# A change to a kernel

A Trainium2 kernel in raw Bass. Each change is traced through the code before it is run; then its result is given, and at the end why.

## The inputs

The reference program's inputs, by name, type and shape:

~~~text
x: float32 [8, 256, 256]
condB_tauraws: float32 [8]
cond_256: float32 [8, 64]
condB_bn2: float32 [8]
cond_1024: float32 [8, 256]
itok_B_0_2: int32 [8]
itok_B_0_6: int32 [8]
itok_B_0_63: int32 [8]
L0_cond_tau_ctx: float32 []
L0_cond_Wg: float32 [256, 512]
L0_cond_bg: float32 [256]
L0_cond_Wn1: float32 [64, 256]
L0_cond_bn1: float32 [64]
L0_cond_Wsoma: float32 [256, 256]
L0_cond_bsoma: float32 [256]
L0_cond_Wtemp: float32 [256, 256]
L0_cond_btemp: float32 [256]
L0_cond_Wout: float32 [256, 256]
L0_cond_gamma: float32 [256]
L0_cond_beta: float32 [256]
L0_attn_in_proj_w: float32 [256, 1056]
L0_attn_conv_k: float32 [4, 1, 1056]
L0_attn_conv_b: float32 [1056]
L0_attn_theta: float32 [1, 1, 32, 16, 1]
L0_attn_decay_slopes: float32 [28]
L0_attn_anchor_slopes: float32 [4]
L0_attn_score_scale: float32 [32]
L0_attn_deriv_logits: float32 [3]
L0_attn_W_re: float32 [16, 16]
L0_attn_W_im: float32 [16, 16]
L0_attn_norm_scale: float32 [32]
L0_attn_out_proj_w: float32 [512, 256]
L0_cond2_W1: float32 [256, 64]
L0_cond2_b1: float32 [64]
L0_cond2_v: float32 [64]
L0_ffn_gate_w: float32 [256, 8]
L0_ffn_ew1: float32 [8, 256, 512]
L0_ffn_ew2: float32 [8, 256, 512]
L0_ffn_ew3: float32 [8, 512, 256]
L0_ffn_sw1: float32 [256, 512]
L0_ffn_sw2: float32 [256, 512]
L0_ffn_sw3: float32 [512, 256]
L1_cond_down_w: float32 [8, 256, 128]
L1_cond_down_b: float32 [8, 128]
L1_cond_up_w: float32 [8, 128, 256]
L1_cond_up_b: float32 [8, 256]
L1_cond_ln_g: float32 [8, 256]
L1_cond_ln_b: float32 [8, 256]
L1_attn_wq: float32 [256, 256]
L1_attn_wk: float32 [256, 256]
L1_attn_wv: float32 [256, 256]
L1_attn_wo: float32 [256, 256]
L1_attn_gq: float32 [256]
L1_attn_gk: float32 [256]
L1_attn_gv: float32 [256]
L1_attn_go: float32 [256]
L1_cond2_W: float32 [64, 256, 256]
L1_cond2_b: float32 [64, 256]
L1_ffn_weight: float32 [256, 256]
L1_ffn_bias: float32 [256]
~~~

## The kernel

This version passes the check below. Parts that the changes do not touch are left out, as marked.

~~~python
from contextlib import ExitStack
import concourse.bass as bass
import numpy as np
from concourse import mybir
F32 = mybir.dt.float32
BF16 = mybir.dt.bfloat16
F16 = mybir.dt.float16
I32 = mybir.dt.int32
ACT = mybir.ActivationFunctionType
ALU = mybir.AluOpType
AX = mybir.AxisListType
P = 128
B, S, D = 8, 256, 256
BT = 2
T = BT * S
TILES = B // BT
NS = T // P
DC = D // P
ND = 8
HID = 64
HEADS_B, HD_B = 32, 16
INNER = HEADS_B * HD_B
IC = INNER // P
C_IN = 2 * INNER + HEADS_B
TAPS = 4
NE, FF = 8, 512
EXPERTS = NE + 1
FC = FF // P
BLOCKS = TILES * NS
SLOTS = 2 * BLOCKS + NE
SLOT_PAIRS = SLOTS // 2
NH, HD = 16, 16
MAGIC = 12582912.0
TWO_PI = 6.283185307179586
TWO_PI_HI = 6.28125
TWO_PI_LO = TWO_PI - TWO_PI_HI
PI_SAFE = 3.1415925
NEG = -1e30
VEC_COLS = [("tau", 1 + ND), ("deriv", 3), ("bg", DC), ("btemp", DC), ("bsoma", DC), ("gamma", DC), ("beta", DC),
# ... lines 40 to 42 left out
VEC = {}
# ... lines 44 to 47 left out
NVEC = _at
WEIGHTS = {
# ... lines 50 to 53 left out
CONSTS = {
# ... lines 55 to 58 left out
EARLY = ["ident", "ones", "w_n1", "w_soma", "w_g", "w_n2", "dist", "w_temp", "w_out"]
MID = ["w_in", "head_sel", "head_sum", "w_re", "w_im", "w_proj", "w_1", "v_col", "pool_count", "w_route",
       "expert_no"]
N_EARLY, N_MID = len(EARLY) + 1, len(MID) + 1
DVE_MAXIMA, DVE_SLOPES, DVE_SUMS = 4, 23, 44
SLOT_STEPS, ORDER_STEPS = 20, 24
CHAIN = {"dve_1": 326, "act_1": 64, "dve_3": 212, "act_3": 98}
PAIRS = TILES // 2
class Signal:
    def __init__(self, sem, per_tile, before):
        self.sem, self.per_tile, self.before, self.given = sem, per_tile, before, 0
    def at(self, t, k, u=None):
        if u is None:
            return t * self.per_tile + (self.before + k)
        return t * (2 * self.per_tile) + (self.before + 2 * (k - 1) + u + 1)
def adaln_attention_ffn(nc, dram, out):
    with ExitStack() as ctx:
        def sb(name, shape, dt=F32):
            return ctx.enter_context(nc.sbuf_tensor(name, shape, dt))
        signals = []
        def signal(name, per_tile=1, before=0):
            signals.append((name, Signal(ctx.enter_context(nc.semaphore(name)), per_tile, before)))
            return signals[-1][1]
        def further(last, n, per_tile):
            signals.append((signals[0][0], Signal(last.sem, per_tile, last.before + n * last.per_tile)))
            return signals[-1][1]
        w = {n: sb(n, [p, *shape]) for n, (p, shape) in (WEIGHTS | CONSTS).items()}
        vecs = sb("vecs", [P, NVEC])
        def col(name, k=0, p=P):
            at = VEC[name][0] + k
            return vecs[0:p, at:at + 1]
        expert_w = sb("expert_w", [P, EXPERTS, 2 * DC * FF + FC * D])
        def up_weight(which, c, m):
            at = (which * DC + c) * FF + m * P
            return expert_w[:, 0, at:at + P]
        def down_weight(m, c):
            at = 2 * DC * FF + m * D + c * P
            return expert_w[:, 0, at:at + P]
        def routed_weight(e, at, n):
            return expert_w[:, bass.ds(e, 1), at:at + n].rearrange("p e n -> p (e n)")
# ... lines 99 to 121 left out
        UNITS = 22
        arena_a = sb("arena", [P, UNITS * T])
        spare = expert_w[:, :, :].rearrange("p e n -> p (e n)")
        EXPERT = 2 * DC * FF + FC * D
# ... lines 126 to 128 left out
                def unit(a, n=1, p=P):
                    return arena[0:p, a * T:(a + n) * T]
                def chunks(a, n, units=None):
                    return unit(a, units or n).rearrange("p (c n) -> p c n", c=n)
                def rows(a, n=2):
                    return unit(a, n).rearrange("p (s d) -> p s d", s=NS)
# ... lines 135 to 176 left out
                def part(at, n, pattern, **sizes):
                    return own[:, at:at + n].rearrange(pattern, **sizes)
# ... lines 179 to 185 left out
            def sm(self, at, n, p=P):
                return self.small[0:p, at:at + n]
            def bank(self, k, n=1, p=P):
                b = self.bank0 + k
                return psum[0:p, b, :] if n == 1 else psum[0:p, b:b + n, :]
            def bank_b(self, k, n):
                return psum_b[:, self.bank0 + k:self.bank0 + k + n, 0:T]
            def token_banks(self, k):
                return self.bank(k, 2).rearrange("p a (k d) -> p (a k) d", k=2)
        zpads = [sb("zpad_a", [P, 2, BT, TAPS - 1 + S]), sb("zpad_b", [P, 2, BT, TAPS - 1 + S])]
        psum = ctx.enter_context(nc.psum_tensor("psum", [P, 8, T], F32))
        psum_b = psum[:, :, :].rearrange("p a n -> p (a n)").bitcast(BF16).rearrange("p (a n) -> p a n", a=8)
        streams = [Stream(0, arena_a), Stream(1, arena_b)]
        A = streams[0]
# ... lines 200 to 215 left out
        x1_dram = nc.dram_tensor("x1_scratch", (TILES, P, DC, T), F32).ap()
        pooled_dram = nc.dram_tensor("pooled_scratch", (TILES, P, DC, T), F32).ap()
        rows_dram = nc.dram_tensor("rows_scratch", (TILES, P, NS, D), F32).ap()
        slot_in_dram = nc.dram_tensor("slot_in_scratch", (SLOTS, P, D), F32).ap()
        slot_out_dram = nc.dram_tensor("slot_out_scratch", (SLOTS, P, D), F32).ap()
        x2_dram = nc.dram_tensor("x2_scratch", (TILES, P, DC, T), F32).ap()
# ... lines 222 to 340 left out
        NG = 12 * BT
# ... lines 342 to 359 left out
        v_ready = signal("v_ready")
        pe_logits = signal("pe_logits", NG)
        row_max = signal("row_max", NG)
        probs_ready = signal("probs_ready", NG)
        pe_probs_t = signal("pe_probs_t", NG)
        probs_t = signal("probs_t", NG)
        pe_heads = signal("pe_heads", NG)
        heads_ready = signal("heads_ready", 2 * BT)
        pe_o = signal("pe_o")
# ... lines 369 to 375 left out
            def __init__(self, n):
                self.b, k = divmod(n, 12)
                self.s = 2 * self.b + (k >= 4)
                r = k % 4
                self.heads = [r, r + 4, r + 8, r + 12] if k < 4 else [r, r + 4] if k < 8 else [r + 8, r + 12]
                self.width = P if k < 4 else S
                self.first, self.last = k in (0, 4), k in (3, 11)
        def group(n):
            return Group(n)
        def period(sig):
            return sig.per_tile if sig in once else 2 * sig.per_tile
# ... lines 387 to 391 left out
            def load(name, dst, sig):
                sp.dma_start(dst, dram[name]).then_inc(sig.sem, 16)
            def fetch(dst, src, t, sig):
                sp.dma_start(dst, src[bass.ds(t, 1)].rearrange("a p c n -> (a p) c n")).then_inc(sig.sem, 16)
            def keep(dst, t, src, sig):
                sp.dma_start(dst[bass.ds(t, 1)].rearrange("a p c n -> (a p) c n"), src).then_inc(sig.sem, 16)
# ... lines 398 to 422 left out
            def shared_in(t):
                u = t % 2
                fetch(pooled_in[u], pooled_dram, t, ffn_in[u])
                fetch(x1_in[u], x1_dram, t, ffn_in[u])
                fetch(rows_in[u], rows_dram, t, rows_got[u])
# ... lines 428 to 467 left out
                        def own(dst, name, pattern, to=None):
                            src = dram[name][bass.ds(who, 1)].rearrange(pattern)
                            sp.dma_start(dst, src if to is None else src.broadcast_to(to)).then_inc(own_in[u].sem, 16)
# ... lines 471 to 517 left out
        def _(act):
            a = nc.scalar.activation
            def setup(ins):
                setup_act.given += 1
                ins.then_inc(setup_act.sem, 1)
                act.wait_ge(setup_act.sem, setup_act.given)
# ... lines 524 to 533 left out
            def step(t, ins, sig=None):
                sig = sig or chain
                sig.given += 1
                ins.then_inc(sig.sem, 1)
                act.wait_ge(sig.sem, t * period(sig) + (sig.before + sig.given))
# ... lines 539 to 566 left out
            def z_out(t, s, bank, which, chunk, copied, p=P):
                step(t, a(s.conv[which][0:p, :], s.bank(bank, p=p), ACT.Identity,
                          bias=col("conv_b", chunk, p), scale=col("conv_k", TAPS * chunk + TAPS - 1, p)))
                step(t, a(s.zpad[0:p, which, :, TAPS - 1:], s.bank(bank, p=p).rearrange("p (b n) -> p b n", b=BT),
                          ACT.Copy), copied)
# ... lines 572 to 637 left out
            def shared_expert(t):
                for n in range(2 * FC):
                    act.wait_ge(pe_up.sem, pe_up.at(t, n + 1))
                    step(t, a(act_h[n % 2], psum[:, 3 + n % 2, :], ACT.Tanh, scale=0.5), h_tanh)
            def slot_tanh_of(i, k):
                q = k % 2
                act.wait_ge(pe_slot_h.sem, pe_slot_h.at(i, k + 1))
                a(slot_h[q], psum[:, q, :], ACT.Tanh, scale=0.5).then_inc(slot_tanh.sem, 1)
            def slot_out_of(i, k):
                q = k % 2
                act.wait_ge(pe_slot_g_t.sem, pe_slot_g_t.at(i, k + 1))
                a(slot_g_t[q], psum[:, 4, :].rearrange("p (c n) -> p c n", c=FC), ACT.Copy).then_inc(slot_g_t_ready.sem, 1)
                act.wait_ge(pe_slot_out.sem, pe_slot_out.at(i, k + 1))
                act.wait_ge(slot_stored[q].sem, slot_stored[q].at(i, 0))
                a(slot_out[:, q, :], psum[:, 6, 0:D], ACT.Copy).then_inc(slot_out_ready.sem, 1)
                act.wait_ge(slot_out_ready.sem, slot_out_ready.at(i, k + 1))
                act.dma_start(slot_out_dram[bass.ds(i * 2 + k, 1)].rearrange("a p d -> (a p) d"), slot_out[:, q, :]) \
                    .then_inc(slot_stored[q].sem, 16)
            def adapter(t):
                for u, s in enumerate(streams):
                    act.wait_ge(pe_bottle.sem, pe_bottle.at(t, 1, u))
                    for b in range(BT):
                        step(t, a(s.bottle[:, b * S:(b + 1) * S], s.bank(0)[:, b * S:(b + 1) * S], ACT.Relu,
                                  bias=s.adapt_bd[:, b:b + 1]), bottle_ready if b else None)
                for u, s in enumerate(streams):
                    act.wait_ge(adapt_stats.sem, adapt_stats.at(t, 1, u))
                    step(t, a(s.sm(0, NS), s.stat_var, ACT.Sqrt, bias=col("eps5")), adapt_std)
            def mean_square(t, s, rows, scratch, done):
                for k in range(NS):
                    step(t, a(scratch[:, k, :], rows[:, k, :], ACT.Square, accum_out=s.sm(200 + k, 1)))
                step(t, a(s.sm(204, NS), s.sm(200, NS), ACT.Sqrt, bias=col("eps6"), scale=1.0 / D), done)
            def attention(t):
# ... lines 670 to 683 left out
                def probs_out(n, u, s):
                    g = group(n)
                    act.wait_ge(row_max.sem, row_max.at(t, n + 1, u))
                    if n >= 2:
                        act.wait_ge(pe_probs_t.sem, pe_probs_t.at(t, n - 1, u))
                    for j, head in enumerate(g.heads):
                        cols = slice(j * g.width, (j + 1) * g.width)
                        step(t, a(s.probs[n % 2][:, cols], s.bank(n % 2)[:, cols], ACT.Exp,
                                  bias=s.sm(320 + g.s * NH + head, 1), scale=s.sm(216 + g.s, 1),
                                  accum_out=s.sm(384 + g.s * NH + head, 1)), probs_ready if j == len(g.heads) - 1 else None)
                for n in range(NG):
                    for u, s in enumerate(streams):
                        probs_out(n, u, s)
# ... lines 697 to 704 left out
            def last_ffn(t):
                for u, s in enumerate(streams):
                    act.wait_ge(pe_f8.sem, pe_f8.at(t, 1, u))
                    step(t, a(s.half_t, s.bank(2, 2), ACT.Copy), half_ready)
# ... lines 709 to 728 left out
        def _(dve):
            v = nc.vector
            def setup(ins):
                setup_dve.given += 1
                ins.then_inc(setup_dve.sem, 1)
                dve.wait_ge(setup_dve.sem, setup_dve.given)
            def round_to_even(dst, src):
                return v.tensor_scalar(dst, src, MAGIC, MAGIC, ALU.add, ALU.subtract)
# ... lines 737 to 807 left out
            def float8_values(run, val, tmp, dst):
                run(v.tensor_scalar(val, val, 448.0, -448.0, ALU.min, ALU.max))
                run(v.tensor_scalar(tmp.bitcast(I32), val.bitcast(I32), 0x7F800000, None, ALU.bitwise_and))
                run(v.tensor_scalar(tmp, tmp, 2.0 ** -6, 1.5 * 2.0 ** 20, ALU.max, ALU.mult))
                run(v.tensor_tensor(val, val, tmp, ALU.add))
                run(v.tensor_tensor(dst, val, tmp, ALU.subtract))
            float8_values(setup, raw_f8, f8_tmp, f8_w[:, :, :].rearrange("p c d -> p (c d)"))
            chain = dve_chain_1
            def step(t, ins, sig=None, wait=True):
                sig = sig or chain
                sig.given += 1
                ins.then_inc(sig.sem, 1)
                at = (sig.sem, t * period(sig) + (sig.before + sig.given))
                if wait:
                    dve.wait_ge(*at)
                return at
            def averages(t, dst, src, decay_col, last):
                for c in range(DC):
                    for b in range(BT):
                        tokens = slice(b * S, (b + 1) * S)
                        end = (c, b) == (DC - 1, BT - 1)
                        step(t, v.tensor_tensor_scan(dst[:, c, tokens], decay_col.broadcast_to([P, S]), src[:, c, tokens],
                                                     0.0, ALU.mult, ALU.add), last if end else None, wait=end)
            def row_stats(t, s, rows, last):
                for k in range(NS):
                    step(t, v.bn_stats(s.sm(32 + 6 * k, 6), rows[:, k, :]), wait=k == NS - 1)
                step(t, v.memset(s.sm(620, 1), 0.0), wait=False)
                for k in range(NS):
                    end = k == NS - 1
                    step(t, v.bn_aggr(s.sm(24 + 2 * k, 2), s.sm(32 + 6 * k, 6)), last if end else None, wait=end)
# ... lines 838 to 870 left out
            def tap(t, s, which, chunk, p, j, last):
                acc = s.conv[which][0:p, :].rearrange("p (b n) -> p b n", b=BT)
                return step(t, v.scalar_tensor_tensor(acc, s.zpad[0:p, which, :, j:j + S],
                                                      col("conv_k", TAPS * chunk + j, p), acc, ALU.mult, ALU.add),
                            last if j == TAPS - 2 else None, wait=False)
# ... lines 876 to 904 left out
                def convolutions(c):
                    for u, s in enumerate(streams):
                        done = [None, None]
                        dve.wait_ge(val_copied.sem, val_copied.at(t, c + 1, u))
                        for j in range(TAPS - 1):
                            for which, chunk, last in ((0, c, val_ready), (1, IC + c, gconv_ready)):
                                if j:
                                    dve.wait_ge(*done[which])
                                elif which:
                                    dve.wait_ge(zg_copied.sem, zg_copied.at(t, c + 1, u))
                                done[which] = tap(t, s, which, chunk, P, j, last)
# ... lines 916 to 1002 left out
                    def cols(at):
                        return s.sm(at, NS * NE).rearrange("p (s e) -> p s e", s=NS)
                    def wide(at):
                        return s.sm(at, NS)[:, :, None].broadcast_to([P, NS, NE])
# ... lines 1007 to 1028 left out
            def order():
                def sort(ins):
                    sort_dve.given += 1
                    ins.then_inc(sort_dve.sem, 1)
                    dve.wait_ge(sort_dve.sem, sort_dve.given)
                N = NE * BLOCKS
                a, b = streams[0].sm, streams[1].sm
                def cols(t):
                    return t.rearrange("p (e k) -> p e k", e=NE)
                both, count, run, tmp = a(0, N), a(N, N), a(2 * N, N), a(3 * N, N)
                total, blocks, end, shift = (b(NE * k, NE) for k in range(4))
                sort(v.tensor_tensor(both.rearrange("p (e k) -> p k e", e=NE), picks[:, 0, :, :], picks[:, 1, :, :], ALU.add))
                dve.wait_ge(sort_pe.sem, 2)
                sort(v.tensor_copy(count, psum[:, 1, 0:N]))
                one = w["ones"][:, 0:1].broadcast_to([P, N])
                sort(v.tensor_tensor_scan(run, one, count, 0.0, ALU.mult, ALU.add))
                sort(v.tensor_reduce(out=total, in_=cols(count), axis=AX.X, op=ALU.add))
                sort(v.tensor_scalar(blocks, total, 1.0 / P, (P - 1) / P - 0.5 + 0.5 / P, ALU.mult, ALU.add))
                sort(round_to_even(blocks, blocks))
                sort(v.tensor_tensor_scan(end, one[:, 0:NE], blocks, 0.0, ALU.mult, ALU.add))
                sort(v.tensor_tensor(shift, end, blocks, ALU.subtract))
                sort(v.tensor_scalar(shift, shift, float(P), None, ALU.mult))
                sort(v.tensor_tensor(shift, shift, total, ALU.add))
                sort(v.tensor_tensor(shift, shift, cols(run)[:, :, BLOCKS - 1], ALU.subtract))
                sort(v.tensor_tensor(run, run, count, ALU.subtract))
                sort(v.tensor_tensor(run, run, psum[:, 0, 0:N], ALU.add))
                sort(v.tensor_tensor(cols(run), cols(run), shift[:, :, None].broadcast_to([P, NE, BLOCKS]), ALU.add))
                for c in range(2):
                    sort(v.tensor_tensor(cols(tmp), cols(run), picks[:, c, :, :].rearrange("p k e -> p e k"), ALU.mult))
                    sort(v.tensor_reduce(out=b(64, BLOCKS), in_=tmp.rearrange("p (e k) -> p k e", e=NE), axis=AX.X, op=ALU.add))
                    sort(v.tensor_copy(slots[:, c, :], b(64, BLOCKS)))
                assert sort_dve.given == SLOT_STEPS
                ended = b(128, SLOTS * (NE - 1), 1).rearrange("p (j e) -> p j e", j=SLOTS)
                dve.wait_ge(order_in.sem, 32)
                sort(v.tensor_tensor(ended, slot_block,
                                     end[0:1, None, 0:NE - 1].broadcast_to([1, SLOTS, NE - 1]), ALU.is_ge))
                sort(v.tensor_reduce(out=b(416, SLOTS, 1), in_=ended, axis=AX.X, op=ALU.add))
                sort(v.tensor_scalar(b(416, SLOTS, 1), b(416, SLOTS, 1), 1.0, None, ALU.add))
                sort(v.tensor_copy(slot_expert[:, :], b(416, SLOTS, 1)))
            def shared_expert(t):
                for u in (0, 1):
                    for m in range(FC):
                        n = u * FC + m
                        dve.wait_ge(h_tanh.sem, h_tanh.at(t, n + 1))
                        step(t, v.scalar_tensor_tensor(act_h[n % 2], act_h[n % 2], 1.0, psum[:, 3 + n % 2, :],
                                                       ALU.add, ALU.mult), h_read)
                        step(t, v.scalar_tensor_tensor(g_buf[:, m, :], act_h[n % 2], 0.5, psum[:, 5 + n % 2, :],
                                                       ALU.mult, ALU.mult), g_ready)
                    dve.wait_ge(pe_down.sem, pe_down.at(t, u + 1))
                    x1 = x1_in[u]
                    v.tensor_tensor(x1[:, 0, :], x1[:, 0, :], psum[:, 0, :], ALU.add)
                    step(t, v.tensor_tensor(x1[:, 1, :], x1[:, 1, :], psum[:, 7, :], ALU.add), x2_ready)
            def slot_gate(i, k):
                q = k % 2
                dve.wait_ge(slot_tanh.sem, slot_tanh.at(i, k + 1))
                v.scalar_tensor_tensor(slot_h[q], slot_h[q], 1.0, psum[:, q, :], ALU.add, ALU.mult) \
                    .then_inc(slot_h_ready.sem, 1)
                dve.wait_ge(slot_h_ready.sem, slot_h_ready.at(i, k + 1))
                dve.wait_ge(pe_slot_u.sem, pe_slot_u.at(i, k + 1))
                v.scalar_tensor_tensor(slot_g[q], slot_h[q], 0.5, psum[:, 2 + q, :], ALU.mult, ALU.mult) \
                    .then_inc(slot_g_ready.sem, 1)
            def slot_tokens(i, k):
                dve.wait_ge(pe_slot_t.sem, pe_slot_t.at(i, k + 1))
                v.tensor_copy(slot_t[:, k % 2, :, :], psum[:, 5, 0:D].rearrange("p (c n) -> p c n", c=DC)) \
                    .then_inc(slot_t_ready.sem, 1)
            def picked(t):
                for u, s in enumerate(streams):
                    at = bass.ds((t * 2 + u) * NS, NS)
                    step(t, v.tensor_copy(s.sm(608, 2 * NS).rearrange("p (c s) -> p c s", c=2), shares[:, :, at]))
                for u, s in enumerate(streams):
                    dve.wait_ge(gathered[u].sem, gathered[u].at(t, 2 * NS * 16))
                    for c in range(2):
                        for k in range(NS):
                            row, share, end = s.picked[0][:, k, :], s.sm(608 + NS * c + k, 1), k == NS - 1
                            if c == 0:
                                step(t, v.tensor_scalar(row, row, share, None, ALU.mult), wait=end)
                            else:
                                step(t, v.scalar_tensor_tensor(row, s.picked[1][:, k, :], share, row, ALU.mult, ALU.add),
                                     picked_sum if end else None, wait=end)
                for u, s in enumerate(streams):
                    dve.wait_ge(pe_picked_t.sem, pe_picked_t.at(t, 1, u))
                    dve.wait_ge(x2_in[u].sem, x2_in[u].at(t, 16))
                    step(t, v.tensor_tensor(s.x, s.x, s.bank(0, 2), ALU.add), x2_whole)
            def adapter(t):
                for u, s in enumerate(streams):
                    dve.wait_ge(pe_adapt.sem, pe_adapt.at(t, 1, u))
                    row_stats(t, s, s.token_banks(1), adapt_stats)
                for u, s in enumerate(streams):
                    dve.wait_ge(adapt_std.sem, adapt_std.at(t, 1, u))
                    step(t, v.reciprocal(s.sm(4, NS), s.sm(0, NS)))
                    for k in range(NS):
                        step(t, v.tensor_scalar(s.attn_in[:, k, :], s.token_banks(1)[:, k, :], s.stat[:, k, 0:1],
                                                s.sm(4 + k, 1), ALU.subtract, ALU.mult), wait=k == NS - 1)
                    dve.wait_ge(own_in[u].sem, own_in[u].at(t, 8 * BT * 16))
                    for k, op in ((0, ALU.mult), (1, ALU.add)):
                        for b in range(BT):
                            mine = s.attn_in[:, 2 * b:2 * b + 2, :]
                            row = s.adapt_rows[:, k, b, :][:, None, :].broadcast_to([P, 2, D])
                            step(t, v.tensor_tensor(mine, mine, row, op), adapt_ready if (b, k) == (1, 1) else None)
            def to_integers(t, s, rows, g, dst, scale_at, last):
                row = g_rows[:, g, :][:, None, :].broadcast_to([P, NS, D])
                step(t, v.tensor_tensor(s.scaled_in, rows, row, ALU.mult))
                top, scale, r = s.sm(212, NS), s.sm(scale_at, NS), s.sm(208, NS)
                step(t, v.tensor_reduce(out=top, in_=s.scaled_in, axis=AX.X, op=ALU.max, apply_absolute_value=True))
                step(t, v.tensor_tensor(top, top, r, ALU.mult))
                step(t, v.tensor_scalar(scale, top, 1e-5, 1.0 / 127, ALU.max, ALU.mult))
                step(t, v.reciprocal(top, scale))
                step(t, v.tensor_tensor(top, top, r, ALU.mult))
                step(t, v.tensor_tensor(s.scaled_in, s.scaled_in, top[:, :, None].broadcast_to([P, NS, D]), ALU.mult))
                step(t, round_to_even(dst, s.scaled_in), last)
            def diagonals(t, s, at, last):
                for k in range(NS):
                    end = k == NS - 1
                    step(t, v.tensor_scalar(s.row_diag[:, k, :], w["ident"][:, :], s.sm(at + k, 1), None, ALU.mult),
                         last if end else None, wait=end)
            def attention(t):
                dve.wait_ge(g_rows_in.sem, 16)
                for g in range(3):
                    for u, s in enumerate(streams):
                        if g == 0:
                            dve.wait_ge(rms_in.sem, rms_in.at(t, 1, u))
                            step(t, v.reciprocal(s.sm(208, NS), s.sm(204, NS)))
                        else:
                            dve.wait_ge(pe_int_t.sem, pe_int_t.at(t, g, u))
                        to_integers(t, s, s.attn_in, g, s.int_rows, 224 + 4 * g, int_ready)
                        if g == 0:
                            step(t, v.tensor_scalar(s.sm(216, NS), s.sm(224, NS), qk_scale[:, 0:1], None, ALU.mult))
                            step(t, v.tensor_scalar(s.sm(220, NS), s.sm(216, NS), -1.0, None, ALU.mult))
                        if g == 1:
                            diagonals(t, s, 228, diag_ready)
                        if g == 2:
                            step(t, v.tensor_scalar(s.sm(232, NS), s.sm(232, NS), w_scale[:, 2:3], None, ALU.mult))
                for u, s in enumerate(streams):
                    dve.wait_ge(pe_k.sem, pe_k.at(t, 1, u))
                    dve.wait_ge(scale_ready.sem, scale_ready.at(t, 1, u))
                    dve.wait_ge(out_stored[u].sem, out_stored[u].at(t, 0))
                    step(t, v.tensor_tensor(s.k_t, s.bank(0, 4), s.kscale_b[:, None, :].broadcast_to([P, 4, T]), ALU.mult),
                         k_ready)
                for u, s in enumerate(streams):
                    dve.wait_ge(pe_v.sem, pe_v.at(t, 1, u))
                    for k in range(NS):
                        end = k == NS - 1
                        step(t, v.tensor_scalar(s.v_rows[:, k, :], s.token_banks(2)[:, k, :], s.sm(232 + k, 1), None,
                                                ALU.mult), v_ready if end else None, wait=end)
                def maxima(n, u, s):
                    g = group(n)
                    dve.wait_ge(pe_logits.sem, pe_logits.at(t, n + 1, u))
                    at, per = g.s * NH, len(g.heads)
                    raw = s.sm(448 + at, NH)[:, g.heads[0]:g.heads[-1] + 1:4]
                    step(t, v.tensor_reduce(out=raw, in_=s.bank(n % 2).rearrange("p (j k) -> p j k", j=per),
                                            axis=AX.X, op=ALU.max))
                    step(t, v.tensor_scalar(s.sm(320 + at, NH)[:, g.heads[0]:g.heads[-1] + 1:4], raw,
                                            s.sm(220 + g.s, 1), None, ALU.mult), row_max)
                def probs_t_out(n, u, s):
                    g = group(n)
                    dve.wait_ge(pe_probs_t.sem, pe_probs_t.at(t, n + 1, u))
                    if n >= 2:
                        dve.wait_ge(pe_heads.sem, pe_heads.at(t, n - 1, u))
                    step(t, v.tensor_copy(s.probs_tt[n % 2], s.bank(2)), probs_t)
                def quotients(n, u, s):
                    g = group(n)
                    if g.last:
                        dve.wait_ge(pe_heads.sem, pe_heads.at(t, n + 1, u))
                        sums = s.sm(512 + g.s * NH, NH)
                        step(t, v.reciprocal(sums, s.sm(384 + g.s * NH, NH)))
                        step(t, v.tensor_tensor(s.head_out[:, g.s, :].rearrange("p (h d) -> p h d", h=NH),
                                                s.bank(3)[:, (g.s % 2) * D:(g.s % 2 + 1) * D].rearrange("p (h d) -> p h d", h=NH),
                                                sums[:, :, None].broadcast_to([P, NH, HD]), ALU.mult), heads_ready)
                for u, s in enumerate(streams):
                    maxima(0, u, s)
                for n in range(NG):
                    if n + 1 < NG:
                        for u, s in enumerate(streams):
                            maxima(n + 1, u, s)
                    for u, s in enumerate(streams):
                        probs_t_out(n, u, s)
                    if n >= 2:
                        for u, s in enumerate(streams):
                            quotients(n - 2, u, s)
                for n in (NG - 2, NG - 1):
                    for u, s in enumerate(streams):
                        quotients(n, u, s)
                for u, s in enumerate(streams):
                    dve.wait_ge(rms_in.sem, rms_in.at(t, 2, u))
                    step(t, v.reciprocal(s.sm(208, NS), s.sm(204, NS)))
                    to_integers(t, s, s.head_out, 3, s.y_rows, 236, int_ready)
                    step(t, v.tensor_scalar(s.sm(236, NS), s.sm(236, NS), w_scale[:, 3:4], None, ALU.mult))
                    diagonals(t, s, 236, diag_ready)
                for u, s in enumerate(streams):
                    dve.wait_ge(scale_ready.sem, scale_ready.at(t, 2, u))
                    dve.wait_ge(pe_o.sem, pe_o.at(t, 1, u))
                    step(t, v.tensor_tensor(s.f8_a[:, 0, :], s.bank(3), s.yscale_b, ALU.mult), wait=False)
                    step(t, v.tensor_tensor(s.f8_a[:, 1, :], s.bank(0), s.yscale_b, ALU.mult))
                    step(t, v.tensor_tensor(s.x, s.x, s.f8_a, ALU.add), x3_ready)
            def last_ffn(t):
                for u, s in enumerate(streams):
                    dve.wait_ge(pe_cat.sem, pe_cat.at(t, 1, u))
                    for c in range(DC):
                        for b in range(BT):
                            tokens = slice(b * S, (b + 1) * S)
                            step(t, v.tensor_scalar(s.f8_a[:, c, tokens], s.bank(1 + c)[:, tokens], s.cat_b[:, b, c:c + 1],
                                                    None, ALU.add), wait=(c, b) == (DC - 1, BT - 1))
                    given = []
                    def run(ins):
                        given.append(ins)
                        step(t, ins, f8_ready if len(given) == 5 else None)
                    float8_values(run, *(z.rearrange("p c n -> p (c n)") for z in (s.f8_a, s.f8_b, s.f8_q)))
                for u, s in enumerate(streams):
                    dve.wait_ge(half_ready.sem, half_ready.at(t, 1, u))
                    for c in range(DC):
                        end = c == DC - 1
                        step(t, v.scalar_tensor_tensor(s.out_t[:, c, :], s.half_t[:, c, :], col("fbias", c), s.x[:, c, :],
                                                       ALU.add, ALU.add), out_ready if end else None, wait=end)
            with dve.Fori(0, PAIRS) as t:
                condition(t)
                scan_attention(t)
                pool_prompt(t)
                route(t)
            order()
            with dve.Fori(0, PAIRS) as t:
                shared_expert(t)
            slot_tokens(0, 0)
            slot_gate(0, 0)
            slot_tokens(0, 1)
            with dve.Fori(0, SLOT_PAIRS - 1) as i:
                for k in (1, 2):
                    slot_gate(i, k)
                    slot_tokens(i, k + 1)
            slot_gate(SLOT_PAIRS - 1, 1)
            chain = dve_chain_3
            with dve.Fori(0, PAIRS) as t:
                picked(t)
                adapter(t)
                attention(t)
                last_ffn(t)
        @block.tensor
        def _(pe):
            mm = nc.tensor.matmul
            def add_up(dst, pairs):
                for k, (lhs, rhs) in enumerate(pairs):
                    ins = mm(dst, lhs, rhs, start=k == 0, stop=k == len(pairs) - 1)
                return ins
            dve_sums = setup_dve
            pe.wait_ge(dve_sums.sem, DVE_SUMS)
            pe.wait_ge(loads["early"].sem, 16 * N_EARLY)
            mm(psum[:, 0, 0:4], w["ones"][:, 0:1].broadcast_to([P, P]), sm(44, 4), start=True, stop=True).then_inc(setup_pe.sem, 1)
            pe.wait_ge(setup_dve.sem, DVE_SUMS + 1)
            def condition(t):
                for u, s in enumerate(streams):
                    pe.wait_ge(x_in[u].sem, x_in[u].at(t, 16))
                    pe.wait_ge(picks_ready.sem, picks_ready.at(t, 0, u))
                    add_up(s.bank(0, p=HID), [(w["w_n1"][:, c, :], s.x[:, c, :]) for c in range(DC)])
                    for e in range(DC):
                        ins = add_up(s.bank(1 + e), [(w["w_soma"][:, c, e * P:(e + 1) * P], s.x[:, c, :]) for c in range(DC)])
# ... lines 1283 to 1294 left out
                def mod_rows(s, d):
                    mm(s.bank(2 + d % 2), w["ident"][0:ND, d:d + 1].broadcast_to([ND, P]), s.mod,
                       start=True, stop=True).then_inc(pe_mod_rows.sem, 1)
# ... lines 1298 to 1331 left out
                def z_part(s, bank, at, width, done):
                    add_up(s.bank(bank, p=width), [(w["w_in"][:, c, at:at + width], s.cond[:, c, :]) for c in range(DC)]) \
                        .then_inc(done.sem, 1)
                def head_rows(s, bank, c, src):
                    return mm(s.bank(bank), w["head_sel"][:, c, :], src, start=True, stop=True)
# ... lines 1337 to 1420 left out
            def order():
                both = streams[0].sm(0, NE * BLOCKS)
                pe.wait_ge(order_in.sem, 32)
                pe.wait_ge(sort_dve.sem, 1)
                for bank, what in ((0, earlier), (1, w["ones"][:, 0:1].broadcast_to([P, P]))):
                    mm(psum[:, bank, 0:NE * BLOCKS], what, both, start=True, stop=True).then_inc(sort_pe.sem, 1)
# ... lines 1427 to 1444 left out
            def slot_turn(i, k):
                pe.wait_ge(slot_rows_in[k % 2].sem, slot_rows_in[k % 2].at(i, 16 * (k // 2 + 1)))
                for c in range(DC):
                    ins = nc.tensor.transpose(psum[:, 5, c * P:(c + 1) * P], slot_rows[:, k % 2, c * P:(c + 1) * P],
                                              w["ident"][:, :])
                ins.then_inc(pe_slot_t.sem, 1)
            def slot_up(i, k, which, done):
                expert = pe.value_load(slot_expert[0:1, bass.ds(i * 2 + k, 1)])
                if which == 0:
                    pe.wait_ge(slot_t_ready.sem, slot_t_ready.at(i, k + 1))
                add_up(psum[:, 2 * which + k % 2, :],
                       [(slot_t[:, k % 2, c, :], routed_weight(expert, (which * DC + c) * FF, FF)) for c in range(DC)]) \
                    .then_inc(done.sem, 1)
            def slot_turn_g(i, k):
                pe.wait_ge(slot_g_ready.sem, slot_g_ready.at(i, k + 1))
                for m in range(FC):
                    ins = nc.tensor.transpose(psum[:, 4, m * P:(m + 1) * P], slot_g[k % 2][:, m * P:(m + 1) * P],
                                              w["ident"][:, :])
                ins.then_inc(pe_slot_g_t.sem, 1)
            def slot_down(i, k):
                expert = pe.value_load(slot_expert[0:1, bass.ds(i * 2 + k, 1)])
                pe.wait_ge(slot_out_ready.sem, slot_out_ready.at(i, k))
                pe.wait_ge(slot_g_t_ready.sem, slot_g_t_ready.at(i, k + 1))
                add_up(psum[:, 6, 0:D],
                       [(slot_g_t[k % 2][:, m, :], routed_weight(expert, 2 * DC * FF + m * D, D)) for m in range(FC)]) \
                    .then_inc(pe_slot_out.sem, 1)
            def slot_step(i, k, last=False):
                slot_up(i, k, 0, pe_slot_h)
                slot_turn_g(i, k - 1)
                slot_up(i, k, 1, pe_slot_u)
                if not last:
                    slot_turn(i, k + 1)
                slot_down(i, k - 1)
            def picked(t):
                for u, s in enumerate(streams):
                    pe.wait_ge(out_ready.sem, out_ready.at(t, 0, u))
                    pe.wait_ge(picked_sum.sem, picked_sum.at(t, 1, u))
                    for c in range(DC):
                        for k in range(NS):
                            ins = nc.tensor.transpose(s.bank(c)[:, k * P:(k + 1) * P],
                                                      s.picked[0][:, k, c * P:(c + 1) * P], w["ident"][:, :])
                    ins.then_inc(pe_picked_t.sem, 1)
# ... lines 1487 to 1506 left out
                    ins.then_inc(pe_adapt.sem, 1)
            def integers_t(s, rows):
                for c in range(DC):
                    for k in range(NS):
                        ins = nc.tensor.transpose(s.bank_b(c, 1)[:, 0, k * P:(k + 1) * P], rows[:, k, c * P:(c + 1) * P],
                                                  ident_b[:, :])
                return ins
            def attention(t):
                for g in range(3):
                    for u, s in enumerate(streams):
                        pe.wait_ge(int_ready.sem, int_ready.at(t, g + 1, u))
                        if g == 1:
                            pe.wait_ge(q_ready.sem, q_ready.at(t, 1, u))
                        if g == 2:
                            pe.wait_ge(k_ready.sem, k_ready.at(t, 1, u))
                        integers_t(s, s.int_rows).then_inc(pe_int_t.sem, 1)
                        if g == 1:
                            pe.wait_ge(diag_ready.sem, diag_ready.at(t, 1, u))
                            mm(s.bank(2), w["ones"][:, 0:1].broadcast_to([P, P]), s.row_diag.rearrange("p s q -> p (s q)"),
                               start=True, stop=True).then_inc(pe_scale.sem, 1)
                    for u, s in enumerate(streams):
                        pe.wait_ge(int_t.sem, int_t.at(t, g + 1, u))
                        if g == 1:
                            pe.wait_ge(scale_ready.sem, scale_ready.at(t, 1, u))
                        if g < 2:
                            for k in range(4):
                                ins = add_up(s.bank(k), [(tern_qk[:, g, c, k * P:(k + 1) * P], s.int_tt[:, c, :])
                                                         for c in range(DC)])
                            ins.then_inc((pe_q, pe_k)[g].sem, 1)
                        else:
                            for k in range(NS):
                                ins = add_up(s.token_banks(2)[:, k, :],
                                             [(s.int_tt[:, c, k * P:(k + 1) * P], tern_vo[:, 0, c, :]) for c in range(DC)])
                            ins.then_inc(pe_v.sem, 1)
                def logits(n, u, s):
                    g = group(n)
                    if n == 0:
                        pe.wait_ge(v_ready.sem, v_ready.at(t, 1, u))
                    if n >= 2:
                        pe.wait_ge(probs_ready.sem, probs_ready.at(t, n - 1, u))
                    bank = s.bank(n % 2)
                    per = len(g.heads)
                    mm(bank.rearrange("p (j k) -> p j k", j=per)[:, :, g.width - P:], ident_b[:, :],
                       causal_a[:, 0:per * P].rearrange("p (j k) -> p j k", j=per), start=True, stop=False,
                       skip_group_check=True)
                    for j, head in enumerate(g.heads):
                        lanes = slice(32 * (head % 4), 32 * (head % 4) + 32)
                        ins = mm(bank[:, j * g.width:(j + 1) * g.width], s.q_t[lanes, head // 4, g.s * P:(g.s + 1) * P],
                                 s.k_t[lanes, head // 4, g.b * S:g.b * S + g.width], start=False, stop=j == per - 1,
                                 skip_group_check=True)
                    ins.then_inc(pe_logits.sem, 1)
                def transposed(n, u, s):
                    pe.wait_ge(probs_ready.sem, probs_ready.at(t, n + 1, u))
                    if n:
                        pe.wait_ge(probs_t.sem, probs_t.at(t, n, u))
                    for k in range(4):
                        ins = nc.tensor.transpose(s.bank(2)[:, k * P:(k + 1) * P], s.probs[n % 2][:, k * P:(k + 1) * P],
                                                  w["ident"][:, :])
                    ins.then_inc(pe_probs_t.sem, 1)
                def weighted(n, u, s):
                    g = group(n)
                    pe.wait_ge(probs_t.sem, probs_t.at(t, n + 1, u))
                    if g.first and g.s:
                        pe.wait_ge(heads_ready.sem, heads_ready.at(t, g.s, u))
                    for j, head in enumerate(g.heads):
                        for kc in range(g.width // P):
                            at = j * g.width + kc * P
                            col0 = (g.s % 2) * D + head * HD
                            ins = mm(s.bank(3)[:, col0:col0 + HD], s.probs_tt[n % 2][:, at:at + P],
                                     s.v_rows[:, 2 * g.b + kc, head * HD:(head + 1) * HD], start=kc == 0,
                                     stop=kc == g.width // P - 1)
                    ins.then_inc(pe_heads.sem, 1)
                for u, s in enumerate(streams):
                    logits(0, u, s)
                for n in range(NG):
                    if n + 1 < NG:
                        for u, s in enumerate(streams):
                            logits(n + 1, u, s)
                    for u, s in enumerate(streams):
                        transposed(n, u, s)
                    if n:
                        for u, s in enumerate(streams):
                            weighted(n - 1, u, s)
                for u, s in enumerate(streams):
                    weighted(NG - 1, u, s)
                for u, s in enumerate(streams):
                    pe.wait_ge(int_ready.sem, int_ready.at(t, 4, u))
                    integers_t(s, s.y_rows).then_inc(pe_int_t.sem, 1)
                    pe.wait_ge(diag_ready.sem, diag_ready.at(t, 2, u))
                    mm(s.bank(2), w["ones"][:, 0:1].broadcast_to([P, P]), s.row_diag.rearrange("p s q -> p (s q)"),
                       start=True, stop=True).then_inc(pe_scale.sem, 1)
                for u, s in enumerate(streams):
                    pe.wait_ge(int_t.sem, int_t.at(t, 4, u))
                    for e, bank in ((0, 3), (1, 0)):
                        ins = add_up(s.bank(bank), [(tern_vo[:, 1, c, e * P:(e + 1) * P], s.y_tt[:, c, :]) for c in range(DC)])
                    ins.then_inc(pe_o.sem, 1)
            def last_ffn(t):
                for u, s in enumerate(streams):
                    pe.wait_ge(x3_ready.sem, x3_ready.at(t, 1, u))
                    for e in range(DC):
                        for b in range(BT):
                            tokens = slice(b * S, (b + 1) * S)
                            ins = add_up(s.bank(1 + e)[:, tokens],
                                         [(s.cat_w[:, b, c, e * P:(e + 1) * P], s.x[:, c, tokens]) for c in range(DC)])
                    ins.then_inc(pe_cat.sem, 1)
                for u, s in enumerate(streams):
                    pe.wait_ge(f8_ready.sem, f8_ready.at(t, 1, u))
                    for e in range(DC):
                        ins = add_up(s.bank(2 + e), [(f8_w[:, c, e * P:(e + 1) * P], s.f8_q[:, c, :]) for c in range(DC)])
                    ins.then_inc(pe_f8.sem, 1)
            with pe.Fori(0, PAIRS) as t:
                condition(t)
                scan_attention(t)
                pool_prompt(t)
            order()
            pe.wait_ge(expert_in.sem, 5 * 16)
            with pe.Fori(0, PAIRS) as t:
                shared_expert(t)
            pe.wait_ge(late_expert_in.sem, (EXPERTS - 5) * 16)
            pe.wait_ge(sort_dve.sem, ORDER_STEPS)
            pe.wait_ge(x2_ready.sem, x2_ready.at(PAIRS, 0))
            slot_turn(0, 0)
            slot_up(0, 0, 0, pe_slot_h)
            slot_up(0, 0, 1, pe_slot_u)
            slot_turn(0, 1)
            with pe.Fori(0, SLOT_PAIRS - 1) as i:
                for k in (1, 2):
                    slot_step(i, k)
            slot_step(SLOT_PAIRS - 1, 1, last=True)
            slot_turn_g(SLOT_PAIRS - 1, 1)
            slot_down(SLOT_PAIRS - 1, 1)
            with pe.Fori(0, PAIRS) as t:
                picked(t)
                adapter(t)
                attention(t)
                last_ffn(t)
        for name, s in signals:
            per = period(s)
            if s.given and per and per != s.given: print("BAD", name, per, s.given)
def setup_arrays(inputs):
    f = {n: np.asarray(a) for n, a in inputs.items()}
    def rows(a, k):
        return a.reshape(k, P, -1).transpose(1, 0, 2)
    def lhs(a, k):
        return rows(a.T, k)
    vecs = np.zeros((P, NVEC), np.float32)
    def put(name, a):
        at, n = VEC[name]
        a = np.asarray(a)
        vecs[:a.shape[0], at:at + n] = a.reshape(a.shape[0], n)
    def chunk_cols(a, k):
        return a.reshape(k, P).T
    put("tau", np.broadcast_to(np.concatenate([f["L0_cond_tau_ctx"].reshape(1), f["condB_tauraws"]]), (P, 1 + ND)))
    put("deriv", np.broadcast_to(f["L0_attn_deriv_logits"], (P, 3)))
    for name, key in (("bg", "bg"), ("btemp", "btemp"), ("bsoma", "bsoma"), ("gamma", "gamma"), ("beta", "beta")):
        put(name, chunk_cols(f["L0_cond_" + key], DC))
    put("bn1", f["L0_cond_bn1"].reshape(HID, 1))
    put("bn2", f["condB_bn2"].reshape(ND, 1))
# ... lines 1665 to 1674 left out
    put("norm_re", np.tile(f["L0_attn_norm_scale"][:HD_B], P // HD_B).reshape(-1, 1))
    put("norm_im", np.tile(f["L0_attn_norm_scale"][HD_B:], P // HD_B).reshape(-1, 1))
# ... lines 1677 to 1680 left out
    def block_diagonal(a):
        out = np.zeros((P, P), np.float32)
        for k in range(P // HD_B):
            out[k * HD_B:(k + 1) * HD_B, k * HD_B:(k + 1) * HD_B] = a
        return out
# ... lines 1686 to 1732 left out
def kernel(**inputs):
    import concourse.bacc as bacc
    from concourse.bass_utils import run_bass_kernel_spmd
    nc = bacc.Bacc("TRN2", target_bir_lowering=False, num_devices=1)
    arrays = setup_arrays(inputs)
    dram = {n: nc.dram_tensor("in_" + n, a.shape, mybir.dt.from_np(a.dtype), kind="ExternalInput").ap()
            for n, a in arrays.items()}
    out = nc.dram_tensor("out_t", (TILES, P, DC, T), F32, kind="ExternalOutput").ap()
    adaln_attention_ffn(nc, dram, out)
    r = run_bass_kernel_spmd(nc, [{"in_" + n: a for n, a in arrays.items()}], core_ids=[0])
    y = np.asarray(r.results[0]["out_t"])
    return y.transpose(0, 3, 2, 1).reshape(B, S, D)
~~~

## The check

Each version is built for the chip and then run in the instruction-level simulator with its race detector on. The run must end, and the outputs must be finite and agree with the reference within bounds. A version can fail by a data race, a semaphore race, a deadlock, NaN or inf, wrong values, a read of memory that it has not written, or a refusal by the build. The simulator fills memory that was never written with NaN and refuses most reads of bytes that still belong to an earlier tile.

## Change 1, to the kernel above

~~~diff
--- before.py
+++ after.py
@@ -1105,7 +1105,6 @@
                             else:
                                 step(t, v.scalar_tensor_tensor(row, s.picked[1][:, k, :], share, row, ALU.mult, ALU.add),
                                      picked_sum if end else None, wait=end)
-                for u, s in enumerate(streams):
                     dve.wait_ge(pe_picked_t.sem, pe_picked_t.at(t, 1, u))
                     dve.wait_ge(x2_in[u].sem, x2_in[u].at(t, 16))
                     step(t, v.tensor_tensor(s.x, s.x, s.bank(0, 2), ALU.add), x2_whole)
@@ -1197,14 +1196,14 @@
                 for u, s in enumerate(streams):
                     maxima(0, u, s)
                 for n in range(NG):
+                    if n >= 2:
+                        for u, s in enumerate(streams):
+                            quotients(n - 2, u, s)
                     if n + 1 < NG:
                         for u, s in enumerate(streams):
                             maxima(n + 1, u, s)
                     for u, s in enumerate(streams):
                         probs_t_out(n, u, s)
-                    if n >= 2:
-                        for u, s in enumerate(streams):
-                            quotients(n - 2, u, s)
                 for n in (NG - 2, NG - 1):
                     for u, s in enumerate(streams):
                         quotients(n, u, s)
@@ -1579,14 +1578,13 @@
                 for u, s in enumerate(streams):
                     logits(0, u, s)
                 for n in range(NG):
-                    if n + 1 < NG:
-                        for u, s in enumerate(streams):
+                    for u, s in enumerate(streams):
+                        if n + 1 < NG:
                             logits(n + 1, u, s)
+                        if n:
+                            weighted(n - 1, u, s)
                     for u, s in enumerate(streams):
                         transposed(n, u, s)
-                    if n:
-                        for u, s in enumerate(streams):
-                            weighted(n - 1, u, s)
                 for u, s in enumerate(streams):
                     weighted(NG - 1, u, s)
                 for u, s in enumerate(streams):
~~~

### Trace

1. The diff, hunk by hunk.
   - DVE `picked`: the third `for u, s` header goes, so the `pe_picked_t` and `x2_in` waits and the `s.x` add follow each stream's own row sums. Touches banks 0-1 of the stream, `s.x`, `x2_whole`.
   - DVE `attention`: `quotients(n - 2)` moves to the head of trip n. Touches bank 3, `sm(384..)`, `sm(512..)`, `head_out`, `pe_heads`, `heads_ready`.
   - PE `attention`: `weighted(n - 1)` moves ahead of `transposed(n)`, interleaved with `logits(n + 1)` per stream. Touches banks 0-3, `probs_tt`, `v_rows`, `pe_logits`, `pe_heads`, `pe_probs_t`.

2. `picked`: can DVE at u=0 wait for something that needs its own u=1 work? It waits for `pe_picked_t.at(t, 1, 0)`, which PE gives after `picked_sum.at(t, 1, 0)` and `out_ready.at(t, 0, 0)`. The first is given by the u=0 row sums just issued, the second by the previous trip, or in the first trip by the initial `before` increments. PE needs nothing of stream 1 for that increment. The producers of `gathered` and `x2_in` are left out; no printed line makes stream 0's fetch depend on stream 1's sums.

3. `picked` numbering and data. `picked_sum` is still given u=0 then u=1, as is `x2_whole`, so each `at(t, 1, u)` names the same instruction. `chain` steps keep their relative order, because the add counts on `x2_whole`. The add reads `s.bank(0, 2)` after PE's last transpose and `s.x` after the fetch's full 16. Stream 1's later operations use its own `picked` and `sm` slots.

4. PE numbering: with logits and weighted interleaved, does any semaphore count change meaning? In trip n the sequence is logits(n+1,0), weighted(n-1,0), logits(n+1,1), weighted(n-1,1), transposed(n,0), transposed(n,1). Each semaphore separately still sees u=0 then u=1 for rising n, matching `before + 2 * (k - 1) + u + 1`. Totals are unchanged: 24 groups per stream, with weighted(23) after the loop.

5. First trips. PE n=0: logits(1), then transposed(0) after probs_ready 1. DVE n=0: maxima(1), then probs_t_out(0). PE n=1: logits(2,0) needs probs_ready 1; weighted(0,0) needs probs_t 1, from DVE trip 0, which needs only PE trip 0. `g.first and g.s` is false for s=0. Bank 3 last held V; `logits(0)` waited for `v_ready`, which orders that DVE read before weighted(0).

6. Trip 5: does weighted(4) now block transposed(5) while DVE waits for it? Group 4 has s=1 and first set, so it waits for `heads_ready.at(t, 1, u)`, given by quotients(3). DVE trip 5 now starts with quotients(3), which waits for pe_heads 4, i.e. weighted(3) from PE trip 4. DVE trip 4 needed logits(5) and transposed(4), both PE trip 4. So quotients(3) runs for both streams before DVE asks for logits(6) or transposed(5). With hunk 3 alone this would be a cycle; hunk 2 opens it.

7. Other boundaries: weighted(12) waits for heads_ready 2 from quotients(11), DVE trip 13; weighted(16) waits for 3 from quotients(15), trip 17. Same pattern. quotients(23) waits for pe_heads 24, from the weighted after PE's loop, which needs probs_t 24 from DVE trip 23. No ring.

8. Bank 3 collision. The Trainium skill's PSUM page makes any two engines on one bank and quadrant at once an error, even at disjoint columns. Trips 13 and 17 repeat this, and the final `pe_o` matmuls into bank 3 follow `int_ready` 4, after DVE's last quotients in a waited chain.

9. Remaining buffers. probs_t_out(n) overwrites `probs_tt[n % 2]` after pe_heads n-1, weighted(n-2). transposed(n) overwrites bank 2 after probs_t n. logits(n+1) reuses its bank after probs_ready n, itself behind row_max. ACT writes `probs[n % 2]` after pe_probs_t n-1.

10. Quotients reads ACT's sums at 384: pe_heads 4 follows transposed(3) on PE, which waited for probs_ready 4, so all four groups' sums are in. Regions 320, 384, 448 and 512 are 64 columns each and disjoint. In `weighted`, each head's start and stop pair stays adjacent in bank 3, so no open group is cleared.

11. Forecast: the riskiest new access is weighted(4) writing bank 3 ahead of transposed(5); `pe.wait_ge(heads_ready.sem, heads_ready.at(t, g.s, u))` with the early quotients closes both collision and cycle. A residue lies in the unprinted fetch lines behind `x2_in`. A pass is expected.

Verdict before the run: it passes the check (chance of passing: 90 in 100).

### Result

The version passed the check.

## Why change 1 passed

A near version deadlocked:

~~~text
DeadlockException: Deadlock detected!
simulate(): machine quiescent with 32 timeline(s) still parked — deadlock:
  Core 0: DVE waits for PE, PE waits for DVE.
  The program has branches, so an instruction said to be still to come may never run.
  Core 0: DVE is stuck at I-4333 (TensorReduce, kernel.py:1177): pe_logits (Sem233) is 13 and must be >= 14. PE I-6288 (Matmult, kernel.py:1553) adds 1 on each pass of its loop, and PE is stuck in that loop at I-6471; 47 more instructions would add to it.
  Core 0: PE is stuck at I-6471 (M
~~~

From that version to this one:

~~~diff
--- before.py
+++ after.py
@@ -1197,4 +1197,7 @@
                     maxima(0, u, s)
                 for n in range(NG):
+                    if n >= 2:
+                        for u, s in enumerate(streams):
+                            quotients(n - 2, u, s)
                     if n + 1 < NG:
                         for u, s in enumerate(streams):
@@ -1202,7 +1205,4 @@
                     for u, s in enumerate(streams):
                         probs_t_out(n, u, s)
-                    if n >= 2:
-                        for u, s in enumerate(streams):
-                            quotients(n - 2, u, s)
                 for n in (NG - 2, NG - 1):
                     for u, s in enumerate(streams):
~~~

The risk is bank 3 in `attention`. PE now runs `weighted(n - 1)` before `transposed(n)`, so in trip 5 `weighted(4)` (s=1, `g.first`) waits at `pe.wait_ge(heads_ready.sem, heads_ready.at(t, g.s, u))` for `quotients(3)`. That needs only `pe_heads` 4, from `weighted(3)` in PE trip 4.

The moved `quotients(n - 2, u, s)` runs at the head of DVE trip 5, before `maxima(n + 1, u, s)`, so `heads_ready` is given without anything PE has yet to do. n=12 and n=16 repeat this with `quotients(11)` and `quotients(15)`.

The near version kept `quotients` after `probs_t_out`. Its message fits trip 5 exactly: `at(t, k, u)` gives 2·6+1 = 13 for `logits(6)` of stream 0 and 14 for stream 1. PE had issued the first and then met `weighted(4)` for stream 0. DVE was in `maxima(6)` for stream 1, its `TensorReduce`, with `quotients(3)` still behind it. The message is cut off at I-6471, so that instruction being `weighted(4)`'s first matmul is likely, not printed. The rule rests on the Trainium skill's PSUM page: VectorE's queue is strict FIFO and TensorE's matmuls start in program order, so a wait must not stand ahead of the work the other side needs before it can give the awaited increment.

The trace in hindsight. The forecast was right, and step 6 decided it: it named trip 5, `quotients(3)` and the cycle that "hunk 3 alone" would make, which the near version's 13 against 14 matches.

Step 10's "each head's start and stop pair" is false for groups with k < 4: width 128 gives `g.width // P` = 1, a single matmul that both starts and stops. Its conclusion stands. The other counts recheck, among them DVE trips 13 and 17.

Step 2 rested partly on left-out fetch lines behind `gathered` and `x2_in`; the pass settles that doubt for the simulator. Chip behaviour was not run.

To carry over. When an engine's stage is moved ahead of another, find the first trip in which its conditional wait is real (here `g.first and g.s`, n=4), and check that the other engine issues the awaited increment before its own waits on work queued behind that stage.
